# A change to a kernel

A Trainium2 kernel in raw Bass. Each change is traced through the code before it is run; then its result is given, and at the end why.

## The inputs

The reference program's inputs, by name, type and shape:

~~~text
x: float32 [32, 32, 256]
itok_B_1_198: int32 [32]
itok_Bx257_0_4111: int32 [32, 257]
itok_B_37_3939: int32 [32]
L0_cond_weights: float32 [200, 32, 32]
L1_cond_Wq: float32 [256, 256]
L1_cond_Wk: float32 [128, 256]
L1_cond_Wv: float32 [128, 256]
L1_cond_Wo: float32 [256, 256]
L1_cond_q_norm_scale: float32 [32]
L1_cond_k_norm_scale: float32 [32]
L1_cond_k_blocks: float32 [4112, 4, 16, 32]
L1_cond_v_blocks: float32 [4112, 4, 16, 32]
~~~

## The kernel

This version passes the check below. Parts that the changes do not touch are left out, as marked.

~~~python
from contextlib import ExitStack
import numpy as np
import concourse.bass as bass
from concourse import mybir
P = 128
B, C, T = 32, 32, 256
S = 200
H, G, HD = 8, 4, 32
H2 = H // G
BLOCK, WINDOW, NBLK = 16, 128, 257
NPHYS = 16 * NBLK
THETA, EPS = 10000.0, 1e-06
SCALE = 256.0 ** -0.5
QB = P // C
NQ = B // QB
ROWS = B * C
QUAD = 32
MS = WINDOW // BLOCK
EN = 3
NE = EN * B
KEYS = (MS + EN) * BLOCK
TAIL = EN * BLOCK
BH = P // MS
UNITS = B // 2
HALF = 4
KV = 2 * G * HD
BROW = BLOCK * KV
NCH = 4
BIG = 8192.0
MASKED = 1e30
PI = float(np.float32(np.pi))
INV_2PI = float(np.float32(1 / (2 * np.pi)))
MAGIC = 1.5 * 2.0 ** 23
# ... lines 34 to 37 left out
ALU = mybir.AluOpType
ACT = mybir.ActivationFunctionType
X = mybir.AxisListType.X
def two_pi_parts():
    parts, rest = [], 2 * np.pi
    for _ in range(2):
        scale = 2.0 ** (11 - np.floor(np.log2(rest)))
        part = np.floor(rest * scale) / scale
        parts.append(float(part))
        rest -= part
    return parts + [float(np.float32(rest))]
CONST_COLS = {
# ... lines 50 to 70 left out
SPREAD_COLS = 3 * P
FIRST_CONSTS = 9
SECOND_CONSTS = 14
def const_slices():
    out, at = {}, 0
    for name, n in CONST_COLS.items():
        out[name] = slice(at, at + n)
        at += n
    return out, at
# ... lines 80 to 109 left out
def mask_constants():
    return np.zeros((1, 1), np.float32), np.zeros((1, 1), np.float32)
def build(nc, x, cond, kv_len, tables_len, cond_w, w_qkv, w_o, q_scale, k_scale, kv_rows,
# ... lines 113 to 115 left out
    tail_image = nc.dram_tensor("tail_image", (NE, BROW), F32, kind="Internal").ap()
    main_values = nc.dram_tensor("main_values", (B, WINDOW, G * HD), F32, kind="Internal").ap()
    tail_values = nc.dram_tensor("tail_values", (B, TAIL, G * HD), F32, kind="Internal").ap()
    with ExitStack() as ctx:
        def sb(name, shape, dt=F32):
            return ctx.enter_context(nc.sbuf_tensor(name, shape, dt))
        def sem(name):
            return ctx.enter_context(nc.semaphore(name))
        cst = sb("cst", [P, width - SPREAD_COLS])
        at_cst = {name: slice(w.start - SPREAD_COLS, w.stop - SPREAD_COLS) for name, w in where.items()}
        def const(name, rows=slice(0, P)):
            return cst[rows, at_cst[name]]
        ident = const("ident")
# ... lines 129 to 168 left out
        idx_dest = sb("idx_dest", [P, NQ], I32)
        kvu = sb("kvu", [P, UNITS])
        lo = sb("lo", [P, UNITS])
        hi = sb("hi", [P, UNITS])
        first_key = sb("first_key", [P, UNITS])
        middle = sb("middle", [P, UNITS])
        reach = sb("reach", [P, UNITS])
        mask = sb("mask", [P, UNITS, KEYS], BF16)
        away = mask[:, :, :].bitcast(F16)
        posf = sb("posf", [P, NQ])
# ... lines 179 to 181 left out
        w1p = sb("w1p", [P, 2, HD])
        wneg = sb("wneg", [P, 2, HD // 2])
        cosw = sb("cosw", [P, 2, NQ, HD])
        sinw = sb("sinw", [P, 2, NQ, HD])
        x1 = sb("x1", [P, NQ, T])
        x1T = sb("x1T", [P, NQ, 2, P])
        ssk = sb("ssk", [P, NQ, G])
        ssq = sb("ssq", [P, NQ, H])
        rk1 = sb("rk1", [P, HALF, G, HD])
        rk2 = sb("rk2", [P, HALF, G, HD])
        newkv = sb("newkv", [P, NQ, KV])
        q_cos = x_sb
        q_sin = sb("q_sin", [P, NQ, H * HD])
        q_scale_rows = sb("q_scale_rows", [P, UNITS, G])
        V1 = sb("V1", [P, B, G * HD])
        V2 = sb("V2", [P, B, G * HD])
        KT = sb("KT", [P, B, KEYS])
        QT = sb("QT", [P, B, H2, C])
        Sm = sb("Sm", [P, 2, G, KEYS])
        nmax = sb("nmax", [P, UNITS, G])
        esum = sb("esum", [P, UNITS, G])
        rsum = sb("rsum", [P, UNITS, G])
        Pm = sb("Pm", [P, 3, G, KEYS])
        PT2 = sb("PT2", [P, 2, G, P])
        def reused(t, at, shape):
            flat = t.rearrange("p b h t -> p (b h t)") if len(t.shape) == 4 else t
            n = int(np.prod(shape))
            names = "abc"[:len(shape)]
            return flat[:, at:at + n].rearrange(f"p ({' '.join(names)}) -> p {' '.join(names)}",
                                                **dict(zip(names, shape)))
        PT1 = reused(newkv[:, :, :].rearrange("p j n -> p (j n)"), 0, (2, G, P))
        oT = reused(newkv[:, :, :].rearrange("p j n -> p (j n)"), 2 * G * P, (2, H2, P))
        spread_kv = KT[0:B, 6:9, :].rearrange("p b k -> p (b k)")[:, 0:SPREAD_COLS]
        wsel = KT[0:B, 0:6, :].rearrange("p b k -> p (b k)")[:, 0:C * C]
        turned = KT[0:B, 9:15, :].rearrange("p b k -> p (b k)")[:, 0:C * C].rearrange("c (b d) -> c b d", b=B)
        beats, later = (reused(QT[:, :, :, :], k * NQ * NE // 2, (NQ * NE // 2,)).bitcast(F16).rearrange(
            "p (j n) -> p j n", j=NQ) for k in range(2))
        sqk = reused(Sm[:, :, :, :], 0, (NQ, G, HD))
        sqq = reused(Pm[:, :, :, :], 0, (NQ, H, HD))
        bank = [ctx.enter_context(nc.psum_tensor(f"bank{i}", [P, 512], F32)) for i in range(8)]
        def two_tiles(i):
            return bank[i][:, :].rearrange("p (j n) -> p j n", j=2)
# ... lines 224 to 226 left out
        ps_S = bank[0:4]
        ps_PT1, ps_PT2 = bank[4], bank[5]
        ps_oT = bank[6][:, 0:2 * P]
        ps_y = bank[7][:, 0:T]
        l_kvcol, l_spread, l_kvrow, l_condcol, l_cst1, l_cst2, l_cst3, l_wq, l_wkv, l_wo, l_scale = (
# ... lines 232 to 250 left out
        tail_values_here = sem("tail_values_here")
# ... lines 252 to 259 left out
        mask_done = sem("mask_done")
        pad_zero = sem("pad_zero")
        diag_done = sem("diag_done")
        entry_ps = sem("entry_ps")
# ... lines 264 to 279 left out
        q_rms_done = sem("q_rms_done")
        q_read = sem("q_read")
        qrow_done = sem("qrow_done")
        x1_ps = sem("x1_ps")
        x1_done = sem("x1_done")
        qt_ps = sem("qt_ps")
        qt_done = sem("qt_done")
        kt_ps = sem("kt_ps")
        kt_act = sem("kt_act")
        kt_dve = sem("kt_dve")
        s_ps = [sem(f"s_ps{g}") for g in range(G)]
        masked_done = sem("masked_done")
        exp_done = sem("exp_done")
        rsum_done = sem("rsum_done")
        norm_done = sem("norm_done")
        pt1_ps = sem("pt1_ps")
        pt2_ps = sem("pt2_ps")
        pt1_done = sem("pt1_done")
        pt2_done = sem("pt2_done")
        ot_ps = sem("ot_ps")
        ot_done = sem("ot_done")
        y_ps = sem("y_ps")
        y_done = sem("y_done")
        y_stored = sem("y_stored")
        def every_partition(row, n):
            return row.rearrange("(a n) -> a n", a=1).to_broadcast([P, n])
        def half(g):
            return slice(HALF * g, HALF * (g + 1))
        wqkv_rows = w_qkv.rearrange("(k p) n -> p k n", p=P)
        table_cells = tables_len.rearrange("b (n a) -> (b n) a", a=1)
        cache_blocks = kv_rows.rearrange("(n o) f -> n (o f)", o=BLOCK)
        image_rows = tail_image.rearrange("n (o f) -> (n o) f", f=KV)
        KT_ACT = (0, 2, 4, 6)
        def copy_keys(copy, n):
            o = BLOCK // 4 * (n % 4)
            if 4 <= n < 8:
                return copy(KT[:, :, WINDOW:].rearrange("p b (e o) -> p b e o", o=BLOCK)[:, :, :, o:o + 4],
                            bank[min(n, 7)][:, 0:4 * NE].rearrange("p (o b e) -> p b e o", o=4, e=EN))
            batches = slice(BH * (n // 8), BH * (n // 8 + 1))
            return copy(KT[:, batches, 0:WINDOW].rearrange("p b (s o) -> p b s o", o=BLOCK)[:, :, :, o:o + 4],
                        bank[min(n, 7)][:, :].rearrange("p (o b s) -> p b s o", o=4, s=MS))
        block = ctx.enter_context(nc.Block())
        @block.sync
        def _(sp):
            x_rows = x.rearrange("(j p) f -> p j f", p=P)
            sp.dma_start(kv_col[:, :], kv_len.rearrange("(b a) -> b a", a=1)).then_inc(l_kvcol, 16)
            sp.dma_start(spread_kv, consts[0:B, where["spread_kv"]]).then_inc(l_spread, 16)
            for g in range(2):
                sp.dma_start(x_sb[:, half(g), :], x_rows[:, half(g), :]).then_inc(l_x[g], 16)
            sp.dma_start(wqkv_sb[:, :, H * HD:], wqkv_rows[:, :, H * HD:]).then_inc(l_wkv, 16)
            sp.dma_start(wqkv_sb[:, :, 0:H * HD], wqkv_rows[:, :, 0:H * HD]).then_inc(l_wq, 16)
            sp.wait_ge(tails_here, 16)
            sp.dma_start(tail_image, KVt[0:NE, :]).then_inc(tails_stored, 16)
            sp.dma_start(wo_sb[:, :, :], w_o.rearrange("(k p) n -> p k n", p=P)).then_inc(l_wo, 16)
            def store_values(c):
                h, rows = c // 2, slice(64 * (c % 2), 64 * (c % 2 + 1))
                sp.wait_ge(mains_here[h], 16)
                sp.wait_ge(mains_again[h], 16)
                sp.dma_start(main_values[8 * c:8 * (c + 1)].rearrange("b (s o) d -> (b s) o d", o=BLOCK),
                             KVm[rows, h, :].rearrange("p (o f) -> p o f", f=KV)[:, :, G * HD:]
                             ).then_inc(values_stored[c], 16)
            def load_values(c):
                sp.wait_ge(values_stored[c], 16)
                sp.dma_start(V1[:, 8 * c:8 * (c + 1), :], main_values[8 * c:8 * (c + 1)].rearrange("b k d -> k b d")
                             ).then_inc(values_here[c], 16)
            sp.wait_ge(tails_again, 16)
            sp.dma_start(tail_values.rearrange("b (e o) d -> (b e) o d", o=BLOCK),
                         KVt[0:NE, :].rearrange("p (o f) -> p o f", f=KV)[:, :, G * HD:]
                         ).then_inc(tail_values_stored, 16)
            store_values(0)
            sp.wait_ge(tail_values_stored, 16)
            sp.wait_ge(pad_zero, 2)
            sp.dma_start(V2[0:TAIL, :, :], tail_values.rearrange("b k d -> k b d")).then_inc(tail_values_here, 16)
            load_values(0)
            store_values(1)
            store_values(2)
            load_values(1)
            store_values(3)
            load_values(2)
            load_values(3)
            out_rows = out.rearrange("(j p) f -> p j f", p=P)
            for q in range(NQ):
                sp.wait_ge(y_done, q + 1)
                sp.dma_start(out_rows[:, q, :], x1[:, q, :]).then_inc(y_stored, 16)
            sp.wait_ge(y_stored, 16 * NQ)
        @block.gpsimd
        def _(pool):
            def pick(i):
                return bass.IndirectOffsetOnAxis(ap=i, axis=0)
            pool.wait_ge(l_condcol, 16)
            pool.indirect_dma_start(wsel[:, :], None, cond_w, pick(cond_col[:, 0:1]),
                                    bounds_check=S - 1, oob_is_err=False).then_inc(wsel_here, 16)
            pool.wait_ge(idx_table_done, 1)
            pool.indirect_dma_start(blk_i[0:NE, 2:3], None, table_cells, pick(idx_table[0:NE, 2:3]),
                                    bounds_check=B * (NBLK + 1) - 1, oob_is_err=False).then_inc(blk_tail_here, 16)
            for h in range(2):
                pool.indirect_dma_start(blk_i[:, h:h + 1], None, table_cells, pick(idx_table[:, h:h + 1]),
                                        bounds_check=B * (NBLK + 1) - 1, oob_is_err=False).then_inc(blk_main_here, 16)
            pool.wait_ge(blk_tail_here, 16)
            pool.indirect_dma_start(KVt[0:NE, :], None, cache_blocks, pick(blk_i[0:NE, 2:3]),
                                    bounds_check=NPHYS - 1, oob_is_err=False).then_inc(tails_here, 16)
            pool.wait_ge(blk_main_here, 32)
            pool.wait_ge(tails_here, 16)
            for h in range(2):
                pool.indirect_dma_start(KVm[:, h, :], None, cache_blocks, pick(blk_i[:, h:h + 1]),
                                        bounds_check=NPHYS - 1, oob_is_err=False).then_inc(mains_here[h], 16)
            pool.wait_ge(idx_dest_done, 1)
            pool.wait_ge(tails_stored, 16)
            for j in range(NQ):
                if j % HALF == 0:
                    pool.wait_ge(newk_done, j // HALF + 1)
                if j % 2 == 0:
                    pool.wait_ge(newv_done, j // 2 + 1)
                pool.indirect_dma_start(image_rows, pick(idx_dest[:, j:j + 1]), newkv[:, j, :], None,
                                        bounds_check=NE * BLOCK - 1, oob_is_err=False).then_inc(new_stored, 16)
            pool.wait_ge(new_stored, 16 * NQ)
            pool.wait_ge(idx_rep_done, 1)
            pool.indirect_dma_start(KVt[0:NE, :], None, tail_image, pick(idx_rep[0:NE, 2:3]),
                                    bounds_check=NE - 1, oob_is_err=False).then_inc(tails_again, 16)
            pool.wait_ge(mains_here[0], 16)
            pool.indirect_dma_start(KVm[:, 0, :], None, tail_image, pick(idx_rep[:, 0:1]),
                                    bounds_check=NE - 1, oob_is_err=False).then_inc(mains_again[0], 16)
            pool.wait_ge(mains_here[1], 16)
            pool.indirect_dma_start(KVm[:, 1, :], None, tail_image, pick(idx_rep[:, 1:2]),
                                    bounds_check=NE - 1, oob_is_err=False).then_inc(mains_again[1], 16)
            for u in range(UNITS):
                pool.wait_ge(rsum_done, u + 1)
                nc.gpsimd.tensor_tensor(
                    Pm[:, u % 3, :, :], Pm[:, u % 3, :, :],
                    rsum[:, u, :].rearrange("p (g a) -> p g a", a=1).to_broadcast([P, G, KEYS]),
                    ALU.mult).then_inc(norm_done, 1)
        @block.scalar
        def _(act):
            sizes = list(CONST_COLS.values())
            lead, first, second = (sum(sizes[:n]) for n in (1, FIRST_CONSTS, SECOND_CONSTS))
            act.dma_start(cond_col[:, :], cond.rearrange("(b a) -> b a", a=1)).then_inc(l_condcol, 16)
            act.dma_start(cst[:, 0:first - lead], consts[:, lead:first]).then_inc(l_cst1, 16)
            act.dma_start(kv_row[:, :], every_partition(kv_len, B)).then_inc(l_kvrow, 16)
            act.dma_start(cst[:, first - lead:second - lead], consts[:, first:second]).then_inc(l_cst2, 16)
            act.dma_start(cst[:, second - lead:], consts[:, second:]).then_inc(l_cst3, 16)
            act.dma_start(nscale[:, 0, :], every_partition(q_scale, HD)).then_inc(l_scale, 16)
            act.dma_start(nscale[:, 1, :], every_partition(k_scale, HD)).then_inc(l_scale, 16)
            act_steps = [0]
            def act_step(ins):
                act_steps[0] += 1
                ins.then_inc(act_own, 1)
            def act_sync():
                act.wait_ge(act_own, act_steps[0])
            nc.scalar.memzero(PT2[:, :, :, :].rearrange("p s g m -> p (s g m)")).then_inc(pad_zero, 1)
            nc.scalar.memzero(V2[:, :, :].rearrange("p b d -> p (b d)")).then_inc(pad_zero, 1)
            act.wait_ge(l_kvrow, 16)
            act.wait_ge(l_cst1, 16)
            plus, minus = (const("magic")[:, k:k + 1] for k in range(2))
            for c in range(QB):
                rows = slice(QUAD * c, QUAD * (c + 1))
                nc.scalar.activation(posf[rows, :], kv_row[rows, c:B:QB], ACT.Identity,
                                     bias=const("row_t", rows)).then_inc(pos_done, 1)
            act.wait_ge(pos_done, QB)
            for j in range(NQ):
                act_step(nc.scalar.activation(
                    ang[:, :, j, :],
                    const("inv_freq").rearrange("p (k f) -> p k f", k=1).to_broadcast([P, 2, HD // 2]),
                    ACT.Copy, scale=posf[:, j:j + 1]))
            act_sync()
            act_step(nc.scalar.activation(turns[:, 1, :, :], ang[:, 1, :, :], ACT.Identity, scale=INV_2PI,
                                          bias=const("quarter")))
# ... lines 446 to 449 left out
            nc.scalar.activation(turns[:, :, :, :], turns[:, :, :, :], ACT.Identity, bias=minus
                                 ).then_inc(turns_done, 1)
            act.wait_ge(trig_arg, 1)
            nc.scalar.activation(trig[:, :, :, :], ang[:, :, :, :], ACT.Sin).then_inc(trig_done, 1)
            act.wait_ge(x1T_ps, QB)
            for g in range(2):
                for i in range(QB):
                    nc.scalar.copy(x1T[:, half(g), :, QUAD * i:QUAD * (i + 1)].rearrange("p j k d -> p (j k) d"),
                                   bank[i][:, 256 * g:256 * (g + 1)].rearrange("p (n d) -> p n d", d=C)
                                   ).then_inc(x1T_done, 1)
            def split_kv(k):
                act.wait_ge(kv_ps, k + 1)
                nc.scalar.activation(sqk[:, 2 * k:2 * k + 2, :, :],
                                     two_tiles(4 + k)[:, :, 0:G * HD].rearrange("p j (h d) -> p j h d", d=HD),
                                     ACT.Square).then_inc(k_sq_done, 1)
                nc.scalar.copy(newkv[:, 2 * k:2 * k + 2, G * HD:], two_tiles(4 + k)[:, :, G * HD:]
                               ).then_inc(newv_done, 1)
            def root(rms, g, summed, done):
                act.wait_ge(summed, g + 1)
                nc.scalar.activation(rms[:, half(g), :], rms[:, half(g), :], ACT.Sqrt,
                                     bias=const("eps"), scale=1.0 / HD).then_inc(done, 1)
# ... lines 471 to 475 left out
            root(ssk, 1, k_ss_done, k_rms_done)
            act.wait_ge(limits_done, 2)
            act.wait_ge(l_cst3, 16)
            for u in range(UNITS):
                nc.scalar.activation(away[:, u, :], const("keys"), ACT.Abs, bias=middle[:, u:u + 1]
                                     ).then_inc(away_done, 1)
            for k in range(NQ // 2):
                act.wait_ge(qp_ps, k + 1)
                nc.scalar.activation(sqq[:, 2 * k:2 * k + 2, :, :],
                                     two_tiles(k).rearrange("p j (h d) -> p j h d", d=HD),
                                     ACT.Square).then_inc(q_sq_done, 1)
            for k in range(NQ // 2):
                act.wait_ge(x1_ps, k + 1)
                nc.scalar.copy(x1[:, 2 * k:2 * k + 2, :].rearrange("p j f -> p (j f)"), bank[4 + k][:, :]
                               ).then_inc(x1_done, 1)
            for k in range(NQ // 2):
                act.wait_ge(qt_ps, k + 1)
                nc.scalar.copy(QT[:, 8 * k:8 * (k + 1), :, :],
                               bank[4 + k][:, :].rearrange("p (h b t) -> p b h t", h=H2, b=8)).then_inc(qt_done, 1)
            act.wait_ge(q_ss_done, 2)
            for i in range(QB):
                for h in range(H2):
                    src = slice(QUAD * i, QUAD * (i + 1))
                    to = slice(64 * (i % 2) + QUAD * h, 64 * (i % 2) + QUAD * (h + 1))
                    nc.scalar.activation(q_scale_rows[to, i // 2:UNITS:2, :], ssq[src, :, G * h:G * (h + 1)],
                                         ACT.Sqrt, bias=const("eps", src), scale=1.0 / HD).then_inc(q_rms_done, 1)
            def place_keys(n):
                act.wait_ge(kt_ps, n + 1)
                copy_keys(nc.scalar.copy, n).then_inc(kt_act, 1)
            for n in KT_ACT:
                place_keys(n)
            def exps(u):
                for g in range(G):
                    act.wait_ge(masked_done, G * u + g + 1)
                    if u >= 3 and g == 0:
                        act.wait_ge(pt1_ps, u - 2)
                        act.wait_ge(pt2_ps, u - 2)
                    nc.scalar.activation(Pm[:, u % 3, g, :], Sm[:, u % 2, g, :], ACT.Exp, scale=-1.0,
                                         bias=nmax[:, u, g:g + 1], accum_out=esum[:, u, g:g + 1]
                                         ).then_inc(exp_done, 1)
            def copy_pt1(u):
                act.wait_ge(pt1_ps, u + 1)
                if u >= 2:
                    act.wait_ge(ot_ps, u - 1)
                nc.scalar.copy(PT1[:, u % 2, :, :].rearrange("p g m -> p (g m)"), ps_PT1[:, :]).then_inc(pt1_done, 1)
            for n in range(UNITS + 2):
                if n < UNITS:
                    exps(n)
                if n < 4:
                    place_keys(8 + n)
                if n >= 2:
                    copy_pt1(n - 2)
        @block.vector
        def _(dve):
            steps = [0]
            def step(ins):
                steps[0] += 1
                ins.then_inc(dve_own, 1)
            def sync():
                dve.wait_ge(dve_own, steps[0])
            def link(ins):
                step(ins)
                sync()
# ... lines 539 to 548 left out
            link(nc.vector.transpose(turned.rearrange("c b d -> c d b"),
                                     wsel.rearrange("b (c d) -> b d c", c=C)))
            for i in range(QB):
                nc.vector.tensor_tensor(
                    wcd[QUAD * i:QUAD * (i + 1), :, :], turned[:, i:B:QB, :],
# ... lines 554 to 560 left out
            def per_entry(t):
                return t.rearrange("p (b a) -> p b a", a=1).to_broadcast([P, B, EN])
# ... lines 563 to 566 left out
            for par in range(2):
# ... lines 568 to 570 left out
                step(nc.vector.tensor_scalar(first_key[rows, :], kvr_f[rows, 1, par:B:2], -float(BLOCK),
                                             float(WINDOW), ALU.mult, ALU.add))
            dve.wait_ge(pos_done, QB)
            step(nc.vector.tensor_copy(pos_i[:, :], posf[:, :]))
            link(nc.vector.tensor_scalar(kvj_i[:, :], posf[:, :], const("row_t"), None, ALU.subtract))
# ... lines 576 to 590 left out
            def per_tile_entry(t):
                return t.rearrange("p (j a) -> p j a", a=1).to_broadcast([P, NQ, NE])
            def entries(t):
                return t.rearrange("p (a n) -> p a n", a=1).to_broadcast([P, NQ, NE])
# ... lines 595 to 612 left out
            nc.vector.tensor_scalar(entry_diag[:, :], const("ident", slice(0, NE))[:, 0:NE], blk_f[0:NE, 2:3], None,
                                    ALU.mult).then_inc(diag_done, 1)
# ... lines 615 to 656 left out
            def per_tile(w):
                return w.rearrange("p (a f) -> p a f", a=1).to_broadcast([P, NQ, nh])
            def rotation_tables(part):
                for at in (0, nh):
                    step(nc.vector.tensor_tensor(cosw[:, part, :, at:at + nh], trig[:, 1, :, :],
                                                 per_tile(w1p[:, part, at:at + nh]), ALU.mult))
                step(nc.vector.tensor_tensor(sinw[:, part, :, 0:nh], trig[:, 0, :, :],
                                             per_tile(wneg[:, part, :]), ALU.mult))
                link(nc.vector.tensor_tensor(sinw[:, part, :, nh:], trig[:, 0, :, :],
                                             per_tile(w1p[:, part, 0:nh]), ALU.mult))
            def table(t, part, tile, at, n, heads):
                return t[:, part, tile:tile + 2, at:at + n].rearrange("p j (a d) -> p j a d", a=1).to_broadcast(
                    [P, 2, heads, n])
            def rotate_keys(g):
                for k in range(2):
                    dve.wait_ge(newv_done, 2 * g + k + 1)
                    src = two_tiles(4 + 2 * g + k)[:, :, 0:G * HD].rearrange("p j (h d) -> p j h d", d=HD)
                    tile, at = 2 * (2 * g + k), slice(2 * k, 2 * k + 2)
                    step(nc.vector.tensor_tensor(rk1[:, at, :, :], src, table(cosw, 1, tile, 0, HD, G),
                                                 ALU.mult))
                    step(nc.vector.tensor_tensor(rk2[:, at, :, 0:nh], src[:, :, :, nh:],
                                                 table(sinw, 1, tile, 0, nh, G), ALU.mult))
                    step(nc.vector.tensor_tensor(rk2[:, at, :, nh:], src[:, :, :, 0:nh],
                                                 table(sinw, 1, tile, nh, nh, G), ALU.mult))
                sync()
            def scaled(rows, r1, rms, g, heads):
                return nc.vector.tensor_tensor(
                    rows.rearrange("p j (h d) -> p j h d", d=HD), r1[:, :, :, :],
                    rms[:, half(g), :].rearrange("p j (h a) -> p j h a", a=1).to_broadcast([P, HALF, heads, HD]),
                    ALU.mult)
# ... lines 687 to 696 left out
            def heads(t, k):
                return t[:, 2 * k:2 * k + 2, :].rearrange("p j (h d) -> p j h d", d=HD)
# ... lines 699 to 707 left out
            for g in range(2):
                nc.vector.tensor_reduce(ssq[:, half(g), :], sqq[:, half(g), :, :], X, ALU.add).then_inc(q_ss_done, 1)
            for u in range(UNITS):
                dve.wait_ge(away_done, u + 1)
                nc.vector.tensor_scalar(mask[:, u, :], away[:, u, :], reach[:, u:u + 1], MASKED,
                                        ALU.is_gt, ALU.mult).then_inc(mask_done, 1)
            dve.wait_ge(q_rms_done, 2 * QB)
            link(nc.vector.reciprocal(q_scale_rows[:, :, :], q_scale_rows[:, :, :]))
            for n in range(8):
                if n not in KT_ACT:
                    dve.wait_ge(kt_ps, n + 1)
                    copy_keys(nc.vector.tensor_copy, n).then_inc(kt_dve, 1)
            def masked(u):
                if u == 0:
                    dve.wait_ge(mask_done, UNITS)
                if u >= 2:
                    dve.wait_ge(exp_done, G * (u - 1))
                for g in range(G):
                    dve.wait_ge(s_ps[g], u + 1)
                    nc.vector.tensor_tensor_reduce(
                        Sm[:, u % 2, g, :], ps_S[g][:, 0:KEYS], mask[:, u, :], q_scale_rows[:, u, g:g + 1], 3e38,
                        ALU.add, ALU.min,
                        nmax[:, u, g:g + 1]).then_inc(masked_done, 1)
            def invert(u):
                dve.wait_ge(exp_done, G * (u + 1))
                nc.vector.reciprocal(rsum[:, u, :], esum[:, u, :]).then_inc(rsum_done, 1)
            def copy_pt2(u):
                dve.wait_ge(pt2_ps, u + 1)
                if u == 0:
                    dve.wait_ge(pad_zero, 1)
                if u >= 2:
                    dve.wait_ge(ot_ps, u - 1)
                nc.vector.tensor_copy(PT2[0:TAIL, u % 2, :, :].rearrange("p g m -> p (g m)"), ps_PT2[0:TAIL, :]
                                      ).then_inc(pt2_done, 1)
            def copy_ot(q):
                dve.wait_ge(ot_ps, 2 * (q + 1))
                if q >= 2:
                    dve.wait_ge(y_ps, q - 1)
                nc.vector.tensor_copy(oT[:, q % 2, :, :].rearrange("p h (i t) -> p i h t", i=QB),
                                      ps_oT.rearrange("p (i h t) -> p i h t", i=QB, h=H2)).then_inc(ot_done, 1)
            def finish_y(q):
                dve.wait_ge(y_ps, q + 1)
                if q == 0:
                    dve.wait_ge(x1_done, NQ // 2)
                nc.vector.tensor_tensor(x1[:, q, :], ps_y, x1[:, q, :], ALU.add).then_inc(y_done, 1)
            for n in range(UNITS + 4):
                if n < UNITS:
                    masked(n)
                if 1 <= n < UNITS + 1:
                    invert(n - 1)
                if 2 <= n < UNITS + 2:
                    copy_pt2(n - 2)
                if n >= 4 and n % 2 == 0:
                    copy_ot((n - 4) // 2)
                if n >= 5 and n % 2 == 1:
                    finish_y((n - 5) // 2)
        @block.tensor
        def _(pe):
            def x1_columns(j):
                for k in range(2):
                    for i in range(QB):
                        rows = slice(QUAD * i, QUAD * (i + 1))
                        last = nc.tensor.matmul(bank[i][:, C * (2 * j + k):C * (2 * j + k + 1)],
                                                x_sb[rows, j, P * k:P * (k + 1)], wcd[rows, j, :],
                                                start=True, stop=True, skip_group_check=True)
                        if j == NQ - 1 and k == 1:
                            last.then_inc(x1T_ps, 1)
            def project(k, to, columns, done):
                for j in range(2):
                    for f in range(2):
                        last = nc.tensor.matmul(to[:, j, :], x1T[:, 2 * k + j, f, :], wqkv_sb[:, f, columns],
                                                start=(f == 0), stop=(f == 1))
                last.then_inc(done, 1)
            pe.wait_ge(l_spread, 16)
            pe.wait_ge(slots_done, 1)
            for k in range(3):
                last = nc.tensor.matmul(ps_slots[:, k:k + 1], spread_kv[:, P * k:P * (k + 1)], slot_f[:, :],
                                        start=(k == 0), stop=(k == 2), skip_group_check=True)
            last.then_inc(slots_ps, 1)
            for g in range(2):
                pe.wait_ge(l_x[g], 16)
            pe.wait_ge(wcd_done, QB)
            for j in range(NQ):
                x1_columns(j)
            pe.wait_ge(l_cst3, 16)
            pe.wait_ge(diag_done, 1)
            nc.tensor.matmul(ps_entry, const("ones", slice(0, NE)), entry_diag[:, :], start=True, stop=True
                             ).then_inc(entry_ps, 1)
            pe.wait_ge(rows_pick_done, 1)
            nc.tensor.matmul(ps_rows, const("same_i", slice(0, NE)), row_pick[:, :, :].rearrange("p w n -> p (w n)"),
                             start=True, stop=True).then_inc(rows_ps, 1)
            pe.wait_ge(l_wkv, 16)
            for k in range(NQ // 2):
                pe.wait_ge(x1T_done, QB * (k // 2 + 1))
                if k == 2:
                    pe.wait_ge(rows_taken, 1)
# ... lines 804 to 807 left out
            for k in range(NQ // 2):
                pe.wait_ge(newv_done, k + 1)
                pe.wait_ge(newk_done, k // 2 + 1)
                for j in range(2):
                    for f in range(2):
                        last = nc.tensor.transpose(two_tiles(4 + k)[:, j, P * f:P * (f + 1)],
                                                   x1T[:, 2 * k + j, f, :], ident)
                last.then_inc(x1_ps, 1)
            def q_columns(k):
                pe.wait_ge(qrow_done, 3 * (k + 1))
                pe.wait_ge(x1_done, k + 1)
                for h in range(H2):
                    for j in range(2):
                        for part in (q_cos, q_sin):
                            last = nc.tensor.matmul(bank[4 + k][:, 256 * h + P * j:256 * h + P * (j + 1)],
                                                    part[:, 2 * k + j, P * h:P * (h + 1)], ident,
                                                    start=(part is q_cos), stop=(part is q_sin))
                last.then_inc(qt_ps, 1)
            for k in range(NQ // 2):
                q_columns(k)
            def k_columns(n):
                o = 4 * (n % 4)
                for k in range(4):
                    keys = slice((o + k) * KV, (o + k) * KV + G * HD)
                    if 4 <= n < 8:
                        last = nc.tensor.transpose(bank[min(n, 7)][:, NE * k:NE * (k + 1)], KVt[0:NE, keys],
                                                   ident[0:NE, 0:NE])
                    else:
                        last = nc.tensor.transpose(bank[min(n, 7)][:, P * k:P * (k + 1)], KVm[:, n // 8, keys], ident)
                last.then_inc(kt_ps, 1)
            pe.wait_ge(mains_here[0], 16)
            for n in range(8):
# ... lines 840 to 846 left out
            def scores(u):
                if u == 0:
                    pe.wait_ge(kt_act, len(KT_ACT))
                    pe.wait_ge(kt_dve, 8 - len(KT_ACT))
                if u == UNITS // 2:
                    pe.wait_ge(kt_act, len(KT_ACT) + 4)
                for par in range(2):
                    b = 2 * u + par
                    for g in range(G):
                        if u >= 1 and par == 0:
                            pe.wait_ge(masked_done, G * (u - 1) + g + 1)
                        rows = slice(QUAD * g, QUAD * (g + 1))
                        last = nc.tensor.matmul(ps_S[g][64 * par:64 * (par + 1), 0:KEYS],
                                                QT[rows, b, :, :].rearrange("p h t -> p (h t)"), KT[rows, b, :],
                                                start=True, stop=True, skip_group_check=True)
                        if par == 1:
                            last.then_inc(s_ps[g], 1)
            def p_columns(u):
                pe.wait_ge(norm_done, u + 1)
                if u >= 1:
                    pe.wait_ge(pt1_done, u)
                for g in range(G):
                    last = nc.tensor.transpose(ps_PT1[:, P * g:P * (g + 1)], Pm[:, u % 3, g, 0:WINDOW], ident)
                last.then_inc(pt1_ps, 1)
                if u >= 1:
                    pe.wait_ge(pt2_done, u)
                for g in range(G):
                    last = nc.tensor.transpose(ps_PT2[0:TAIL, P * g:P * (g + 1)], Pm[:, u % 3, g, WINDOW:], ident)
                last.then_inc(pt2_ps, 1)
            def values(u):
                if u % 4 == 0:
                    pe.wait_ge(values_here[u // 4], 16)
                if u == 0:
                    pe.wait_ge(tail_values_here, 16)
                if u % 2 == 0 and u >= 2:
                    pe.wait_ge(ot_done, u // 2)
                pe.wait_ge(pt1_done, u + 1)
                pe.wait_ge(pt2_done, u + 1)
                for vals, cols in ((V1, PT1), (V2, PT2)):
                    for par in range(2):
                        for g in range(G):
                            at = P * (u % 2) + 64 * par
                            last = nc.tensor.matmul(
                                ps_oT[QUAD * g:QUAD * (g + 1), at:at + 64], vals[:, 2 * u + par, HD * g:HD * (g + 1)],
                                cols[:, u % 2, g, 64 * par:64 * (par + 1)],
                                start=(vals is V1 and u % 2 == 0 and par == 0), stop=True, skip_group_check=True)
                last.then_inc(ot_ps, 1)
            def output(q):
                if q == 0:
                    pe.wait_ge(l_wo, 16)
                if q == 0:
                    pe.wait_ge(kt_act, len(KT_ACT) + 4)
                else:
                    pe.wait_ge(y_done, q)
                pe.wait_ge(ot_done, q + 1)
                for h in range(H2):
                    last = nc.tensor.matmul(ps_y, oT[:, q % 2, h, :], wo_sb[:, h, :], start=(h == 0), stop=(h == 1))
                last.then_inc(y_ps, 1)
            for n in range(UNITS + 4):
                if n < UNITS:
                    scores(n)
                if n < 4:
                    if n == 0:
                        pe.wait_ge(mains_here[1], 16)
                        pe.wait_ge(mains_again[1], 16)
                    else:
                        pe.wait_ge(kt_act, len(KT_ACT) + n)
                    k_columns(8 + n)
                if 3 <= n < UNITS + 3:
                    values(n - 3)
                if 2 <= n < UNITS + 2:
                    p_columns(n - 2)
                if n >= 5 and n % 2 == 1:
                    output((n - 5) // 2)
def kernel(x, itok_B_1_198, itok_Bx257_0_4111, itok_B_37_3939, L0_cond_weights, L1_cond_Wq, L1_cond_Wk,
           L1_cond_Wv, L1_cond_Wo, L1_cond_q_norm_scale, L1_cond_k_norm_scale, L1_cond_k_blocks,
           L1_cond_v_blocks):
    import concourse.bacc as bacc
    import ml_dtypes
    from concourse.bass_utils import run_bass_kernel_spmd as run
    def q_order(w):
        return np.asarray(w).reshape(G, H2, HD, -1).transpose(1, 0, 2, 3).reshape(H * HD, -1)
    wo_T = np.asarray(L1_cond_Wo).T
    mask_left, mask_band = mask_constants()
    arrays = {
        "x": np.asarray(x).reshape(ROWS, T),
        "cond": np.asarray(itok_B_1_198),
        "kv_len": np.asarray(itok_B_37_3939),
        "tables_len": np.concatenate([np.asarray(itok_Bx257_0_4111), np.asarray(itok_B_37_3939)[:, None]], axis=1),
        "cond_w": np.asarray(L0_cond_weights).reshape(S, C * C),
        "w_qkv": np.concatenate([q_order(L1_cond_Wq).T, np.asarray(L1_cond_Wk).T, np.asarray(L1_cond_Wv).T], axis=1),
        "w_o": q_order(wo_T),
        "q_scale": np.asarray(L1_cond_q_norm_scale),
        "k_scale": np.asarray(L1_cond_k_norm_scale),
        "kv_rows": np.concatenate([np.asarray(a).transpose(0, 2, 1, 3).reshape(NPHYS * BLOCK, G * HD)
                                   for a in (L1_cond_k_blocks, L1_cond_v_blocks)], axis=1),
        "consts": constants(),
        "mask_left": mask_left.astype(ml_dtypes.bfloat16),
        "mask_band": mask_band.astype(ml_dtypes.bfloat16),
    }
    nc = bacc.Bacc("TRN2", target_bir_lowering=False, num_devices=1)
    arrays = {k: np.ascontiguousarray(a) for k, a in arrays.items()}
    aps = [nc.dram_tensor(k, a.shape, mybir.dt.from_np(a.dtype), kind="ExternalInput").ap()
           for k, a in arrays.items()]
    out = nc.dram_tensor("out", (ROWS, T), F32, kind="ExternalOutput").ap()
    new_rows = nc.dram_tensor("new_rows", (ROWS, 2 * G * HD), F32, kind="Internal").ap()
    dyn_mask = nc.dram_tensor("dyn_mask", (B, KEYS), BF16, kind="Internal").ap()
    build(nc, *aps, out, new_rows, dyn_mask)
    r = run(nc, [arrays], core_ids=[0])
    return r.results[0]["out"].reshape(B, C, T)
~~~

## The check

Each version is built for the chip and then run in the instruction-level simulator with its race detector on. The run must end, and the outputs must be finite and agree with the reference within bounds. A version can fail by a data race, a semaphore race, a deadlock, NaN or inf, wrong values, a read of memory that it has not written, or a refusal by the build. The simulator fills memory that was never written with NaN and refuses most reads of bytes that still belong to an earlier tile.

## Change 1, to the kernel above

~~~diff
--- before.py
+++ after.py
@@ -202,6 +202,7 @@
         esum = sb("esum", [P, UNITS, G])
         rsum = sb("rsum", [P, UNITS, G])
         Pm = sb("Pm", [P, 3, G, KEYS])
+        Pt = sb("Pt", [P, 2, G, 2, 64])
         PT2 = sb("PT2", [P, 2, G, P])
         def reused(t, at, shape):
             flat = t.rearrange("p b h t -> p (b h t)") if len(t.shape) == 4 else t
@@ -292,11 +293,13 @@
         exp_done = sem("exp_done")
         rsum_done = sem("rsum_done")
         norm_done = sem("norm_done")
+        tail_norm_done = sem("tail_norm_done")
         pt1_ps = sem("pt1_ps")
         pt2_ps = sem("pt2_ps")
         pt1_done = sem("pt1_done")
         pt2_done = sem("pt2_done")
         ot_ps = sem("ot_ps")
+        quad_ps = sem("quad_ps")
         ot_done = sem("ot_done")
         y_ps = sem("y_ps")
         y_done = sem("y_done")
@@ -349,7 +352,11 @@
             store_values(0)
             sp.wait_ge(tail_values_stored, 16)
             sp.wait_ge(pad_zero, 2)
-            sp.dma_start(V2[0:TAIL, :, :], tail_values.rearrange("b k d -> k b d")).then_inc(tail_values_here, 16)
+            for odd in range(2):
+                for par in range(2):
+                    sp.dma_start(V2[64 * odd:64 * odd + TAIL, 2 * odd + par::QB, :],
+                                 tail_values[2 * odd + par::QB].rearrange("q k d -> k q d")
+                                 ).then_inc(tail_values_here, 16)
             load_values(0)
             store_values(1)
             store_values(2)
@@ -404,10 +411,15 @@
                                     bounds_check=NE - 1, oob_is_err=False).then_inc(mains_again[1], 16)
             for u in range(UNITS):
                 pool.wait_ge(rsum_done, u + 1)
-                nc.gpsimd.tensor_tensor(
-                    Pm[:, u % 3, :, :], Pm[:, u % 3, :, :],
-                    rsum[:, u, :].rearrange("p (g a) -> p g a", a=1).to_broadcast([P, G, KEYS]),
-                    ALU.mult).then_inc(norm_done, 1)
+                inverse = rsum[:, u, :].rearrange("p (g a) -> p g a", a=1)
+                nc.gpsimd.tensor_tensor(Pm[:, u % 3, :, 0:WINDOW], Pm[:, u % 3, :, 0:WINDOW],
+                                        inverse.to_broadcast([P, G, WINDOW]), ALU.mult).then_inc(norm_done, 1)
+                if u == 0:
+                    pool.wait_ge(pad_zero, 2)
+                if u >= 4 and u % 2 == 0:
+                    pool.wait_ge(pt2_ps, u // 2 - 1)
+                nc.gpsimd.tensor_tensor(Pt[:, u // 2 % 2, :, u % 2, 0:TAIL], Pm[:, u % 3, :, WINDOW:],
+                                        inverse.to_broadcast([P, G, TAIL]), ALU.mult).then_inc(tail_norm_done, 1)
         @block.scalar
         def _(act):
             sizes = list(CONST_COLS.values())
@@ -425,8 +437,8 @@
                 ins.then_inc(act_own, 1)
             def act_sync():
                 act.wait_ge(act_own, act_steps[0])
-            nc.scalar.memzero(PT2[:, :, :, :].rearrange("p s g m -> p (s g m)")).then_inc(pad_zero, 1)
             nc.scalar.memzero(V2[:, :, :].rearrange("p b d -> p (b d)")).then_inc(pad_zero, 1)
+            nc.scalar.memzero(Pt[:, :, :, :, :].rearrange("p s g u k -> p (s g u k)")).then_inc(pad_zero, 1)
             act.wait_ge(l_kvrow, 16)
             act.wait_ge(l_cst1, 16)
             plus, minus = (const("magic")[:, k:k + 1] for k in range(2))
@@ -509,7 +521,7 @@
                     act.wait_ge(masked_done, G * u + g + 1)
                     if u >= 3 and g == 0:
                         act.wait_ge(pt1_ps, u - 2)
-                        act.wait_ge(pt2_ps, u - 2)
+                        act.wait_ge(tail_norm_done, u - 2)
                     nc.scalar.activation(Pm[:, u % 3, g, :], Sm[:, u % 2, g, :], ACT.Exp, scale=-1.0,
                                          bias=nmax[:, u, g:g + 1], accum_out=esum[:, u, g:g + 1]
                                          ).then_inc(exp_done, 1)
@@ -731,16 +743,14 @@
             def invert(u):
                 dve.wait_ge(exp_done, G * (u + 1))
                 nc.vector.reciprocal(rsum[:, u, :], esum[:, u, :]).then_inc(rsum_done, 1)
-            def copy_pt2(u):
-                dve.wait_ge(pt2_ps, u + 1)
-                if u == 0:
-                    dve.wait_ge(pad_zero, 1)
-                if u >= 2:
-                    dve.wait_ge(ot_ps, u - 1)
-                nc.vector.tensor_copy(PT2[0:TAIL, u % 2, :, :].rearrange("p g m -> p (g m)"), ps_PT2[0:TAIL, :]
+            def copy_pt2(q):
+                dve.wait_ge(pt2_ps, q + 1)
+                if q >= 2:
+                    dve.wait_ge(quad_ps, q - 1)
+                nc.vector.tensor_copy(PT2[:, q % 2, :, :].rearrange("p g m -> p (g m)"), ps_PT2[:, :]
                                       ).then_inc(pt2_done, 1)
             def copy_ot(q):
-                dve.wait_ge(ot_ps, 2 * (q + 1))
+                dve.wait_ge(quad_ps, q + 1)
                 if q >= 2:
                     dve.wait_ge(y_ps, q - 1)
                 nc.vector.tensor_copy(oT[:, q % 2, :, :].rearrange("p h (i t) -> p i h t", i=QB),
@@ -755,8 +765,8 @@
                     masked(n)
                 if 1 <= n < UNITS + 1:
                     invert(n - 1)
-                if 2 <= n < UNITS + 2:
-                    copy_pt2(n - 2)
+                if n >= 3 and n % 2 == 1 and n < UNITS + 3:
+                    copy_pt2((n - 3) // 2)
                 if n >= 4 and n % 2 == 0:
                     copy_ot((n - 4) // 2)
                 if n >= 5 and n % 2 == 1:
@@ -868,29 +878,40 @@
                 for g in range(G):
                     last = nc.tensor.transpose(ps_PT1[:, P * g:P * (g + 1)], Pm[:, u % 3, g, 0:WINDOW], ident)
                 last.then_inc(pt1_ps, 1)
-                if u >= 1:
-                    pe.wait_ge(pt2_done, u)
+            def p_tail_columns(q):
+                pe.wait_ge(tail_norm_done, 2 * (q + 1))
+                if q >= 1:
+                    pe.wait_ge(pt2_done, q)
                 for g in range(G):
-                    last = nc.tensor.transpose(ps_PT2[0:TAIL, P * g:P * (g + 1)], Pm[:, u % 3, g, WINDOW:], ident)
+                    last = nc.tensor.transpose(ps_PT2[:, P * g:P * (g + 1)], Pt[:, q % 2, g, :, :].rearrange("p u k -> p (u k)"), ident)
                 last.then_inc(pt2_ps, 1)
             def values(u):
                 if u % 4 == 0:
                     pe.wait_ge(values_here[u // 4], 16)
                 if u == 0:
-                    pe.wait_ge(tail_values_here, 16)
+                    pe.wait_ge(tail_values_here, 64)
                 if u % 2 == 0 and u >= 2:
                     pe.wait_ge(ot_done, u // 2)
                 pe.wait_ge(pt1_done, u + 1)
-                pe.wait_ge(pt2_done, u + 1)
-                for vals, cols in ((V1, PT1), (V2, PT2)):
-                    for par in range(2):
-                        for g in range(G):
-                            at = P * (u % 2) + 64 * par
+                for par in range(2):
+                    for g in range(G):
+                        at = P * (u % 2) + 64 * par
+                        last = nc.tensor.matmul(
+                            ps_oT[QUAD * g:QUAD * (g + 1), at:at + 64], V1[:, 2 * u + par, HD * g:HD * (g + 1)],
+                            PT1[:, u % 2, g, 64 * par:64 * (par + 1)],
+                            start=(u % 2 == 0 and par == 0), stop=True, skip_group_check=True)
+                last.then_inc(ot_ps, 1)
+            def tail_part(q):
+                pe.wait_ge(pt2_done, q + 1)
+                for par in range(2):
+                    for g in range(G):
+                        for odd in range(2):
+                            b, at = QB * q + 2 * odd + par, P * odd + 64 * par
                             last = nc.tensor.matmul(
-                                ps_oT[QUAD * g:QUAD * (g + 1), at:at + 64], vals[:, 2 * u + par, HD * g:HD * (g + 1)],
-                                cols[:, u % 2, g, 64 * par:64 * (par + 1)],
-                                start=(vals is V1 and u % 2 == 0 and par == 0), stop=True, skip_group_check=True)
-                last.then_inc(ot_ps, 1)
+                                ps_oT[QUAD * g:QUAD * (g + 1), at:at + 64], V2[:, b, HD * g:HD * (g + 1)],
+                                PT2[:, q % 2, g, 64 * par:64 * (par + 1)],
+                                start=False, stop=True, skip_group_check=True)
+                last.then_inc(quad_ps, 1)
             def output(q):
                 if q == 0:
                     pe.wait_ge(l_wo, 16)
@@ -914,8 +935,12 @@
                     k_columns(8 + n)
                 if 3 <= n < UNITS + 3:
                     values(n - 3)
+                    if n % 2 == 0:
+                        tail_part((n - 4) // 2)
                 if 2 <= n < UNITS + 2:
                     p_columns(n - 2)
+                    if n % 2 == 1:
+                        p_tail_columns((n - 3) // 2)
                 if n >= 5 and n % 2 == 1:
                     output((n - 5) // 2)
 def kernel(x, itok_B_1_198, itok_Bx257_0_4111, itok_B_37_3939, L0_cond_weights, L1_cond_Wq, L1_cond_Wk,
~~~

### Trace

1. Hunks in order.
 - Allocation: new `Pt`, [128, 2, 4, 2, 64] F32, 4096 bytes per partition.
 - Semaphores: new `tail_norm_done` and `quad_ps`.
 - sync: the single load of `V2[0:TAIL]` becomes four strided loads, each adding 16 to `tail_values_here`.
 - gpsimd: one multiply splits in two, window in place in `Pm` (`norm_done`) and tail into `Pt` (`tail_norm_done`).
 - scalar: the `PT2` memzero is replaced by one of `Pt`, after that of `V2`.
 - scalar, `exps`: the `pt2_ps` wait becomes `tail_norm_done`.
 - vector: `copy_pt2` runs per pair q on all 128 partitions; `copy_ot` waits on `quad_ps`.
 - tensor: `p_tail_columns(q)` and `tail_part(q)` are new and use banks 5 and 6; `values` keeps only `V1`.

2. Loads of `V2`. TAIL = 48, QB = 4. For odd=0, par=0 the target is `V2[0:48, 0::4, :]`, [48, 8, 128], from `tail_values[0::4]`, (8, 48, 128) turned to (48, 8, 128). For odd=1, par=1 it is `V2[64:112, 3::4, :]`. The four loads cover b = 0..31 once each, and the partition stays in dim 0. Could a load land before the memzero? `sp.wait_ge(pad_zero, 2)` stands ahead; only the `V2` and `Pt` memzeros increment it, so 2 means both finished. `tail_values_stored` is waited for just above, so the DRAM source is complete.

3. Count for `tail_values_here`. Four DMAs share one semaphore, and the Trainium skill's DMA page warns that an intermediate count does not say which bytes have landed. The only printed wait is `pe.wait_ge(tail_values_here, 64)`, the full sum, so no mixture of partial completions can satisfy it early. It runs in `values(0)`, at PE n=3, before `tail_part(0)` at n=4 on the same queue.

4. Who writes every byte of `Pt` and `PT2`? `Pt` columns 48:64 of each half come from the memzero, and Pool waits `pad_zero` 2 at u=0 before its first write. PE learns of the pads through `tail_norm_done`, which follows that wait. `PT2` has lost its memzero, but `copy_pt2` now writes `PT2[:, q % 2, :, :]` whole, from bank 5 filled by four [128, 128] transposes: 128 partitions by 512 columns, one exact 2 KiB bank. Nothing unwritten is read; the removed `dve.wait_ge(pad_zero, 1)` guarded only the removed memzero.

5. Layout arithmetic. Row 64·odd + k of the transpose holds tail key k of unit 2q+odd, and columns are 64·par plus the query. `tail_part` uses b = 4q + 2·odd + par, which is 2u + par for u = 2q + odd, and at = 128·odd + 64·par, matching `values`. The contraction covers all 128 rows. For b of an even unit `V2` rows 48:128 are zero; for an odd unit rows 0:64 and 112:128 are zero. The other unit's probabilities meet zeros and are finite. The sum is right.

6. Accumulation in bank 6. Does the later tail add or overwrite? `values(2q)` with par=0 starts on each quadrant g, clearing that bank × quadrant. par=1 and the whole of `values(2q+1)` use start False onto other columns, with bits clear, so they overwrite and set bits. `tail_part(q)` then uses start=False on columns with set bits and adds. The PSUM page states this rule per quadrant and column, and matmuls complete in program order. At n=4 the order is `values(1)`, `tail_part(0)`; at n=18 it is `values(15)`, `tail_part(7)`. No start falls between them.

7. Reading bank 6. `copy_ot(q)` waits `quad_ps` q+1, the last matmul of `tail_part(q)`. PE's next start, `values(2)` at n=5, waits `ot_done` 1. Waiting on `ot_ps` would now be too early, but `copy_ot` no longer does. The remaining `ot_ps` user, `copy_pt1(u)` with `ot_ps` u-1, protects `PT1`, read only by the V1 matmuls; it stays exact.

8. Reuse of `Pm`. `exps(3)` overwrites slot 0 after `pt1_ps` 1 and `tail_norm_done` 1, covering unit 0's transposes and Pool's tail read. `exps(15)` waits for 13, unit 12, also slot 0. The window normalisation precedes `pt1_ps` through `norm_done`. Pool reads the tail columns only after `rsum_done`, which follows all four exps of that unit. The two Pool instructions touch disjoint columns of `Pm`, so no Q7 core needs another's fresh output.

9. Reuse of `Pt`. Pool at u=4 writes slot 0 after `pt2_ps` 1, the end of `p_tail_columns(0)`, that slot's reader. At u=6 it waits 2 for slot 1; at u=14, 6, for q=5 in slot 1. The odd unit writes the same slot later in the queue. PE q waits `tail_norm_done` 2(q+1), hence both halves.

10. Reuse of `PT2` and bank 5. `copy_pt2(2)` waits `quad_ps` 1, the reader of slot 0. `copy_pt2(7)` waits 6, `tail_part(5)`, slot 1. `p_tail_columns(q)` waits `pt2_done` q before rewriting bank 5. Its earlier use by key transposes is drained by the `kt_dve` wait in `scores(0)`.

11. Deadlock. At PE n=3, `p_tail_columns(0)` needs Pool units 0 and 1, just as `p_columns(1)` does before it. DVE n=3 copies pair 0 after `masked(3)` and `invert(2)`; PE issued `scores(3)` earlier. PE n=4 needs that copy, and DVE n=4 then needs PE n=4's `quad_ps` only after `masked(4)`, whose scores head PE n=4. Middle trip, PE n=9: pair 3 needs units 6 and 7; Pool at u=6 needs `pt2_ps` 2, from PE n=5. ACT `exps(9)` needs `tail_norm_done` 7, unit 6. Last trips: pair 7 at PE and DVE n=17, `tail_part(7)` and `copy_ot(7)` at n=18, output and `finish_y(7)` at n=19. Every edge points to an earlier or same-trip, earlier-placed instruction.

12. Legality. Pool's operands are all SBUF; the output is [128, 4, 48] with a step of 128 between groups, and both inputs match. The tail transpose takes a contiguous [128, 128] F32 slice into bank 5. Tail matmuls have 128 rows, 32 output partitions at 32g and 64 columns. The SBUF sum cannot be formed, since allocations (partly left out) are hidden; growth is 4 KiB. Unprinted uses of the changed names are also unseen.

13. Weighing. No fault was found among counts, slots, zero pads or accumulation. The riskiest new access is the late tail addition in bank 6, closed by `dve.wait_ge(quad_ps, q + 1)` together with the placement of `tail_part` after the odd unit's `values`. The residue is space and the open-ended strided slices at build. The forecast is that the version passes.

Verdict before the run: it passes the check (chance of passing: 89 in 100).

### Result

The version passed the check. It also gave the right result on a Trainium2 chip.

## Why change 1 passed

A near version failed with a data race:

~~~text
PsumBankConflict: PSUM bank conflict (core 0): PE WRITE(bank6) and the earlier PE WRITE(bank6) both use PSUM bank 6, partitions 0-31, and nothing orders them: the earlier instruction is PE instruction #266 and engine PE is only synchronized with PE instructions through #249. PSUM collision: two Tensor Engine matmuls from different row tiles (stationary operands at SBUF partitions 0 and 64, tiling mode 64x32) write the same PSUM bank quadrant (partitions 0-31 and 0-31) without ordering. The PE array runs different row tiles of one tiling mode concurrently; on trn2 this is NRT error 1004 (PSUM_COLLISION) at 4 or more fp32 columns per matmul and silently wrong sums at 1-2 columns.
[cut]
~~~

From that version to this one:

~~~diff
--- before.py
+++ after.py
@@ -195,5 +195,5 @@
         q_scale_rows = sb("q_scale_rows", [P, UNITS, G])
         V1 = sb("V1", [P, B, G * HD])
-        V2 = sb("V2", [P, NQ, 2, G * HD])
+        V2 = sb("V2", [P, B, G * HD])
         KT = sb("KT", [P, B, KEYS])
         QT = sb("QT", [P, B, H2, C])
@@ -355,5 +355,5 @@
             for odd in range(2):
                 for par in range(2):
-                    sp.dma_start(V2[64 * odd:64 * odd + TAIL, :, par, :],
+                    sp.dma_start(V2[64 * odd:64 * odd + TAIL, 2 * odd + par::QB, :],
                                  tail_values[2 * odd + par::QB].rearrange("q k d -> k q d")
                                  ).then_inc(tail_values_here, 16)
@@ -438,5 +438,5 @@
             def act_sync():
                 act.wait_ge(act_own, act_steps[0])
-            nc.scalar.memzero(V2[:, :, :, :].rearrange("p q r d -> p (q r d)")).then_inc(pad_zero, 1)
+            nc.scalar.memzero(V2[:, :, :].rearrange("p b d -> p (b d)")).then_inc(pad_zero, 1)
             nc.scalar.memzero(Pt[:, :, :, :, :].rearrange("p s g u k -> p (s g u k)")).then_inc(pad_zero, 1)
             act.wait_ge(l_kvrow, 16)
@@ -907,8 +907,8 @@
                     for g in range(G):
                         for odd in range(2):
-                            rows, at = slice(64 * odd, 64 * (odd + 1)), P * odd + 64 * par
+                            b, at = QB * q + 2 * odd + par, P * odd + 64 * par
                             last = nc.tensor.matmul(
-                                ps_oT[QUAD * g:QUAD * (g + 1), at:at + 64], V2[rows, q, par, HD * g:HD * (g + 1)],
-                                PT2[rows, q % 2, g, 64 * par:64 * (par + 1)],
+                                ps_oT[QUAD * g:QUAD * (g + 1), at:at + 64], V2[:, b, HD * g:HD * (g + 1)],
+                                PT2[:, q % 2, g, 64 * par:64 * (par + 1)],
                                 start=False, stop=True, skip_group_check=True)
                 last.then_inc(quad_ps, 1)
~~~

The place most likely to break is `tail_part`, where two units' tails add into bank 6. For a fixed g, odd 0 and odd 1 write the same 32 output partitions, at columns `P * odd + 64 * par`.

In the near version the operands were `V2[rows, q, par, ...]` and `PT2[rows, q % 2, ...]`, with `rows` = 0:64 or 64:128. The message names exactly these: stationary operands at partitions 0 and 64, tiling mode 64x32, bank 6, partitions 0-31. The pair is likely the odd 0 and odd 1 matmuls of g = 0. Disjoint columns do not help. The rule is stated by the message and by the Trainium skill's PSUM page: different row tiles may not write one bank × quadrant at the same time.

The passing version reads `V2[:, b, HD * g:HD * (g + 1)]` against `PT2[:, q % 2, g, ...]`. Every tail matmul contracts all 128 rows, so no two row tiles exist and the queue's order suffices.

Full rows bring in the other unit's probabilities, so `V2` gets a slot for each batch. The memzero, `sp.wait_ge(pad_zero, 2)` and loads of only 48 rows keep that half zero. The chip run of the passing version was right; the near version on a chip is not run.

The trace in hindsight. Step 5 decided the values: full contraction, with `V2` rows 48:128 zero for an even unit, and 0:64 and 112:128 zero for an odd one. Those ranges recount correctly.

The real risk was not closed as such. Step 12 notes "Tail matmuls have 128 rows" without tying it to row tiles, step 6 relies on program order alone, and step 13 closes its riskiest access with the `quad_ps` wait and the placement of `tail_part` after the odd unit's `values`, neither of which orders two PE writes inside `tail_part`.

Step 12's doubts rested on left-out lines: space and unprinted uses of the changed names. The pass settles that the build finds room and that the strided slices of `V2` are accepted.

To carry over. When matmuls that accumulate into one PSUM bank and quadrant are packed by contraction rows, check the start partition and row count of each stationary operand: different row tiles of one tiling mode with nothing ordering them collide there even on disjoint columns, while full-row operands with zeroed padding avoid it.
